# A change to a kernel

A Trainium2 kernel in Tile. Each change is traced through the code before it is run; then its result is given, and at the end why.

## The inputs

From the reference program:

~~~python
kernel_name = 'mk_recurrent_d2_jaxref_r8_4f5700'
~~~

The reference program's inputs, by name, type and shape:

~~~text
L0_attn_x: float32 [16, 256, 128]
L0_attn_Wq: float32 [128, 512]
L0_attn_Wk: float32 [128, 512]
L0_attn_Wv: float32 [128, 128]
L0_attn_Wg: float32 [128, 128]
L0_attn_Wgk1: float32 [128, 16]
L0_attn_Wgk2: float32 [16, 512]
L0_attn_bgk2: float32 [512]
L0_attn_Wo: float32 [128, 128]
L0_attn_gnw: float32 [32]
L0_ffn_Wg: float32 [8, 128]
L0_ffn_W1: float32 [8, 512, 128]
L0_ffn_b1: float32 [8, 512]
L0_ffn_Wo: float32 [128, 256]
L0_ffn_bo: float32 [128]
L1_attn_w_qkv: float32 [128, 384]
L1_attn_w_proj: float32 [128, 128]
L1_ffn_router_w: float32 [16, 128]
L1_ffn_router_bias: float32 [16]
L1_ffn_bank_mag: float32 [16, 128, 256]
L1_ffn_bank_freq: float32 [16, 128, 256]
L1_ffn_bank_phase: float32 [16, 256]
L1_ffn_bank_down: float32 [16, 256, 128]
L1_ffn_norm_w: float32 [128]
~~~

## The kernel

This version passes the check below. Parts that the changes do not touch are left out, as marked.

~~~python
import itertools
import math
from contextlib import ExitStack
import concourse.bass as bass
# ... lines 5 to 11 stand in the diff
AF = mybir.ActivationFunctionType
ALU = mybir.AluOpType
AX = mybir.AxisListType
PSUM = bass.MemoryType.PSUM
P = 128
D = 128
SEQ = 256
CH = 64
BT = 512
NTL = BT // P
NSQ = BT // SEQ
GH, DK, DV = 4, 128, 32
LOW = 16
E0, H0 = 8, 256
AH, AD = 16, 8
E1, H1 = 16, 256
CPB = 8
CP0 = 4
NCH1 = E1 * H1 // P
NT32 = 4096 // P
SLT0 = (2 * 4096 + E0 * (P - 1)) // P
# ... lines 33 to 40 stand in the diff
NEG = -3.0e38
INV2PI = 1.0 / (2.0 * math.pi)
TWOPI = 6.283185
MAGIC = 12582912.0
LN_EXP = "natural_log_exp_and_others"
TRIG = "silu_and_others"
def bc(ap, shape):
    return ap.to_broadcast(shape)
def ib(ap, n):
    s = list(ap.shape)
    return ap.unsqueeze(len(s)).to_broadcast(s + [n])
# ... lines 52 to 59 left out
):
    nc = tc.nc
    NT = x.shape[0]
    NB = NT // BT
    cst = ctx.enter_context(tc.tile_pool(name="cst", bufs=1, side="left"))
    xv = x.rearrange("(b t p) d -> b p t d", p=P, t=NTL)
    ov = out.rearrange("(b t p) d -> b p t d", p=P, t=NTL)
    xs = [cst.tile([P, NTL, D], F32, tag=f"x{b}", name=f"x{b}") for b in range(NB)]
# ... lines 68 to 74 stand in the diff
    sb_wq = w0p.tile([P, GH * DK], F32, name="sb_wq")
    sb_wk = w0p.tile([P, GH * DK], F32, name="sb_wk")
    sb_wvg = w0p.tile([P, 2 * D], F32, name="sb_wvg")
    sb_wgk1 = w0p.tile([P, GH * 32], F32, name="sb_wgk1")
    sb_wgk2 = w0p.tile([P, DK], F32, name="sb_wgk2")
    sb_wo = w0p.tile([P, D], F32, name="sb_wo")
# ... lines 81 to 103 left out
    ident = cst.tile([P, P], F32, name="ident")
    make_identity(nc, ident)
    upper = cst.tile([P, P], F32, name="upper")
    make_upper_triangular(nc, upper, val=1.0, diag=True)
    causal = cst.tile([P, P], F32, name="causal")
    make_causal_mask(nc, causal, mask_val=NEG)
    rev = cst.tile([P, 16], F32, name="rev")
    nc.gpsimd.iota(rev, pattern=[[-1, 16]], base=16, channel_multiplier=0, allow_small_or_imprecise_dtypes=True)
    enum = cst.tile([P, 16], F32, name="enum")
    nc.gpsimd.iota(enum, pattern=[[1, 16]], base=0, channel_multiplier=0, allow_small_or_imprecise_dtypes=True)
    hmask = cst.tile([P, 4], F32, name="hmask")
    nc.vector.tensor_reduce(
        hmask, ident.rearrange("p (r j d) -> p j r d", r=4, j=4), AX.XY, ALU.add
    )
    one16 = cst.tile([P, 1], F32, name="one16")
# ... lines 119 to 124 stand in the diff
    nc.gpsimd.memset(rmask, 1.0)
    nc.gpsimd.memset(rmask[:, 0 : 2 * BT : CH], 0.0)
    blk = w0p.tile([P, P], F32, name="blk")
    nc.gpsimd.memset(blk, 0.0)
    for h in range(GH):
        nc.gpsimd.memset(blk[h * DV : (h + 1) * DV, h * DV : (h + 1) * DV], 1.0 / DV)
    rm32 = cst.tile([P, E1 * NT32], F32, name="rm32")
    nc.gpsimd.memset(rm32, 1.0)
    nc.gpsimd.memset(rm32[:, 0 : E1 * NT32 : NT32], 0.0)
    ups = cst.tile([P, P], F32, name="ups")
    make_upper_triangular(nc, ups, val=1.0, diag=False)
# ... lines 136 to 147 left out
    padrows = [cst.tile([P, slt], F32, name=f"padrow{lay}") for lay, slt in ((0, SLT0), (1, SLT))]
    dram = ctx.enter_context(tc.tile_pool(name="dram", bufs=1, space=bass.MemoryType.DRAM))
    pad = cst.tile([P, DX], F32, name="pad")
    nc.vector.memset(pad, 0.0)
    xsds, yds, fills = [], [], []
    for lay, slt in ((0, SLT0), (1, SLT)):
        xsds.append(dram.tile([slt * P, DX], F32, name=f"xsd{lay}"))
        yds.append(dram.tile([2 * 4096 + slt * P, D], F32, name=f"yd{lay}"))
# ... lines 156 to 158 left out
    SYNC = mybir.DependencyInfo(mybir.DependencyClass.Sync, mybir.DependencyReason.DATA)
    bank = dram.tile([E1, P, WROW], F32, name="bank")
# ... lines 161 to 173 left out
    def rsqrt_(out_, var, mul, eps):
        nc.gpsimd.tensor_scalar(out_, var, mul, eps, ALU.mult, ALU.add)
        nc.gpsimd.tensor_tensor(out_, out_, mhalf[:, : out_.free_size()], ALU.pow)
    def layernorm_T(pool, ps, xb, xnT, xn):
        mv = pool.tile([P, NTL, 2], F32, tag="mv", name="mv")
        for t in range(NTL):
            st = pool.tile([P, 6], F32, tag="st", name="st")
            nc.vector.bn_stats(st, xb[:, t, :])
            nc.vector.bn_aggr(mv[:, t, :], st)
        rs = pool.tile([P, NTL], F32, tag="rs", name="rs")
        rsqrt_(rs, mv[:, :, 1], 1.0, 1e-5)
        pt = ps.tile([P, NTL, P], F32, tag="ps", name="pt")
        for t in range(NTL):
            nc.vector.tensor_scalar(
                xn[:, t, :], xb[:, t, :], mv[:, t, 0:1], rs[:, t : t + 1], ALU.subtract, ALU.mult
            )
            nc.tensor.transpose(pt[:, t, :], xn[:, t, :], ident)
        nc.scalar.copy(xnT, pt.rearrange("p t k -> p (t k)"))
    def top_one(pool, s, ne, oh, m):
        nc.vector.tensor_reduce(m, s, AX.X, ALU.max)
        cand = pool.tile([P, NT32, ne], F32, tag="rt_c", name="rt_c")
        nc.vector.tensor_tensor(cand, s, ib(m, ne), ALU.is_equal)
        nc.vector.tensor_tensor(
            cand, cand, bc(rev[:, 16 - ne : 16].unsqueeze(1), [P, NT32, ne]), ALU.mult
        )
# ... lines 199 to 205 stand in the diff
        tv1 = pool.tile([P, NT32], F32, tag="rt_t1", name="rt_t1")
        tv2 = pool.tile([P, NT32], F32, tag="rt_t2", name="rt_t2")
        ohs = [pool.tile([P, NT32, ne], F32, tag=f"rt_oh{c}", name=f"rt_oh{c}") for c in range(2)]
        if lay == 0:
            nc.vector.tensor_reduce(tv1, sc, AX.X, ALU.max)
            nc.vector.tensor_tensor(sc, sc, ib(tv1, ne), ALU.subtract)
            nc.scalar.activation(sc, sc, AF.Exp)
# ... lines 213 to 220 stand in the diff
            nc.vector.tensor_scalar(w1_, w1_, 1e-9, None, ALU.add)
            nc.vector.reciprocal(w2_, w1_)
            nc.vector.tensor_tensor(w1_, tv1, w2_, ALU.mult)
            nc.vector.tensor_tensor(w2_, tv2, w2_, ALU.mult)
        else:
            nc.vector.tensor_tensor(w2_, tv2, tv1, ALU.subtract)
            nc.scalar.activation(w2_, w2_, AF.Exp)
            nc.vector.tensor_scalar(w1_, w2_, 1.0, None, ALU.add)
            nc.vector.reciprocal(w1_, w1_)
            nc.vector.tensor_tensor(w2_, w2_, w1_, ALU.mult)
        yield
        msk = pool.tile([P, ne, NT32], F32, tag="rt_c", name="msk")
        nc.vector.tensor_tensor(msk.rearrange("p e n -> p n e"), ohs[0], ohs[1], ALU.add)
        cin = pool.tile([P, ne, NT32], F32, tag="rt_cin", name="cin")
        nc.vector.tensor_tensor_scan(
# ... lines 236 to 245 stand in the diff
        inc = pool.tile([P, ne], F32, tag="rt_inc", name="rt_inc")
        nc.vector.tensor_tensor_scan(inc, ones[:, :ne], nt, 0.0, ALU.mult, ALU.add)
        base = pool.tile([P, ne], F32, tag="rt_base", name="rt_base")
# ... lines 249 to 257 stand in the diff
        for c in range(2):
            nc.vector.tensor_tensor(ohs[c], slot.rearrange("p e n -> p n e"), ohs[c], ALU.mult)
            dsf = pool.tile([P, NT32], F32, tag="rt_d", name="rt_d")
            nc.vector.tensor_reduce(dsf, ohs[c], AX.X, ALU.add)
            di = cst.tile([P, NT32], I32, tag=f"rt_di{c}", name=f"rt_di{lay}{c}")
            nc.vector.tensor_copy(di, dsf)
            dst.append(di)
        yield
        ge = pool.tile([P, slt, ne], F32, tag="rt_ge", name="rt_ge")
# ... lines 267 to 281 left out
        yield
        for c in range(2):
            for b in range(NB):
                nc.gpsimd.tensor_copy(xnx[b][:, :, D:DX], ext[:, c, b * NTL : (b + 1) * NTL, :])
                for t in range(NTL):
                    put = nc.gpsimd.indirect_dma_start(
                        out=xsd, out_offset=bass.IndirectOffsetOnAxis(ap=dst[c][:, b * NTL + t : b * NTL + t + 1], axis=0),
                        in_=xnx[b][:, t, :], in_offset=None,
                    )
# ... lines 291 to 297 stand in the diff
        got = nc.sync.dma_start(xg, xsds[lay][j0 * P : (j0 + n) * P, :].rearrange("(j p) d -> p j d", p=P))
        for put in puts[lay]:
            tc.add_manual_dep(got.ins, put.name, SYNC, reason="rows in slots")
        if after is not None:
            tc.add_manual_dep(got.ins, after, SYNC, reason="behind the gated blocks")
# ... lines 303 to 317 stand in the diff
            r0 = c * 4096 + b * BT
            got = nc.sync.dma_start(gg[:, c], yds[lay][r0 : r0 + BT, :].rearrange("(t p) d -> p t d", p=P))
            for give in gives[lay]:
                tc.add_manual_dep(got.ins, give.name, SYNC, reason="results in rows")
        return gg
    def tile_expert(emap, j, ne):
        return nc.values_load(
            emap[0:1, j : j + 1], engines=[mybir.EngineType.SP], min_val=0, max_val=ne - 1,
            skip_runtime_bounds_check_because="clamped to the experts",
        )
    sc1 = cst.tile([P, NT32, E1], F32, name="sc1")
    emap0 = cst.tile([1, SLT0], I32, name="emap0")
    emap1 = cst.tile([1, SLT], I32, name="emap1")
    w1p = ctx.enter_context(tc.tile_pool(name="wl1", bufs=1, side="left"))
    sb_wr = w1p.tile([P, E1], F32, name="sb_wr")
# ... lines 333 to 338 stand in the diff
        hp = cg.enter_context(tc.tile_pool(name="ghp", bufs=2, side="right"))
        rt = cg.enter_context(tc.tile_pool(name="grt", bufs=1, side="right"))
        p2 = cg.enter_context(tc.tile_pool(name="gp2", bufs=2, space=PSUM))
        ps = cg.enter_context(tc.tile_pool(name="gps", bufs=3, space=PSUM))
        pa = cg.enter_context(tc.tile_pool(name="gpa", bufs=1, space=PSUM))
# ... lines 344 to 349 left out
        held, vcopies = {}, []
        sc0 = rt.tile([P, NT32, E0], F32, name="sc0")
        def scores(b, w, out_, ne, bias=None):
            pl = ps.tile([P, NTL, ne], F32, tag="ps", name="plg")
            for t in range(NTL):
                nc.tensor.matmul(pl[:, t, :], xnTs[b][:, t * P : (t + 1) * P], w, start=True, stop=True)
            o = out_[:, b * NTL : (b + 1) * NTL, :]
            if bias is None:
                nc.scalar.copy(o, pl)
            else:
                nc.vector.tensor_tensor(o, pl, bc(bias.unsqueeze(1), [P, NTL, ne]), ALU.add)
        def decays(b):
            xnT, s_sb = xnTs[b], s_sbs[b]
            p_low = ps.tile([P, BT], F32, tag="ps", name="p_low")
# ... lines 364 to 419 left out
            pv = ps.tile([P, NTL, D], F32, tag="ps", name="pv")
# ... lines 421 to 423 left out
            pg = ps.tile([P, BT], F32, tag="ps", name="pg")
# ... lines 425 to 433 left out
        def mixed(b):
            qg, kk, kg, v, sg, s_sb = held.pop(b)
            po = pa.tile([P, BT], F32, tag="po", name="po")
            for s in range(NSQ):
                for t in (2 * s, 2 * s + 1):
                    pA = ps.tile([P, GH, P], F32, tag="ps", name="pA")
# ... lines 440 to 443 left out
                pf = ps.tile([P, GH, P], F32, tag="ps", name="pf0")
# ... lines 445 to 466 left out
            sq = wk_.tile([P, BT], F32, tag="sq", name="sq")
            nc.scalar.activation(sq, po, AF.Square)
            pss = ps.tile([P, BT], F32, tag="ps", name="pss")
# ... lines 470 to 472 left out
            yT = wk_.tile([P, BT], F32, tag="sq", name="yT")
# ... lines 474 to 476 left out
            p_s = ps.tile([P, NTL, D], F32, tag="ps", name="p_s")
# ... lines 478 to 481 left out
        def experts0():
            for j0 in range(0, SLT0, CP0):
                n = min(CP0, SLT0 - j0)
                xg, di = slots_in(hp, "xg0", 0, j0, n, vcopies[min(FIRST + j0 * SPAN // SLT0, len(vcopies) - 1)].name)
                wts, nbs = [], []
                for j in range(j0, j0 + n):
                    reg = tile_expert(emap0, j, E0)
                    wt = hp.tile([P, 2 * H0], F32, tag="wt0", name="wt0", bufs=5)
# ... lines 490 to 494 left out
                pt = ps.tile([P, CP0, P], F32, tag="ps", name="pxt0")
# ... lines 496 to 501 left out
                for i0 in range(0, n, 2):
                    m = min(2, n - i0)
                    pf = p2.tile([P, 2, 4, P], F32, tag="p2", name="pf0")
# ... lines 505 to 525 left out
                    gts.append(gt)
                    yield
                pe = ps.tile([P, CP0, D], F32, tag="ps", name="pe0")
                for i in range(n):
                    for c in range(2):
                        nc.tensor.matmul(
                            pe[:, i, :], gts[i // 2][:, i % 2, c, :], sb_wo0[:, c, :], start=(c == 0), stop=(c == 1)
                        )
# ... lines 534 to 555 stand in the diff
            yield
        def gated():
            for b in range(NB + 1):
                both = [decays(b)] if b < NB else []
                both += [mixed(b - 1)] if b else []
                while both:
                    for g in list(both):
                        if next(g, both) is both:
                            both.remove(g)
                        else:
                            yield
        for _ in norms(0):
# ... lines 568 to 571 left out
        tiles = experts0()
        main = gated()
        for _ in main:
            for _ in range(2):
                if next(first, tiles) is tiles:
                    break
            done = len(vcopies) - 1 - FIRST
            if done >= 0:
                for _ in range(PACE):
                    next(tiles, None)
        for _ in first:
            pass
        for _ in tiles:
# ... lines 585 to 604 stand in the diff
        for name, c0_ in (("q", 0), ("k", D)):
            wa = kp.tile([P, 4, 32], F32, name=f"w{name}a")
            wb = kp.tile([P, 4, 32], F32, name=f"w{name}b")
            for w_, lo, n_, w0 in ((wa, 0, 24, c0_), (wb, 0, 8, c0_ + 12 * AD)):
                nc.vector.memset(w_, 0.0)
                nc.vector.tensor_copy(
                    w_[:, :, lo : lo + n_], sb_wqkv[:, w0 : w0 + 4 * n_].rearrange("p (s r) -> p s r", s=4)
                )
            sb_wqk.append((wa.rearrange("p s r -> p (s r)"), wb.rearrange("p s r -> p (s r)")))
        (wqA, wqB), (wkA, wkB) = sb_wqk
        mrow = kp.tile([P, 4], F32, name="mrow")
        nc.vector.tensor_reduce(
            mrow, ident.rearrange("p (s r) -> p r s", s=4)[:, 24:28, :], AX.X, ALU.add
        )
        qmask = kp.tile([P, 4], F32, name="qmask")
        nc.vector.tensor_tensor(qmask[:, 0:3], hmask[:, 0:3], mrow[:, 0:3], ALU.add)
        nc.vector.tensor_tensor(qmask[:, 3:4], hmask[:, 0:1], mrow[:, 3:4], ALU.add)
        identb = kp.tile([P, P], BF16, name="identb")
        nc.vector.tensor_copy(identb, ident)
# ... lines 624 to 630 stand in the diff
            nc.vector.memset(ng, 0.0)
            negms.append(ng)
        for i in range(2):
            va = kp.tile([P, NTL, 4, 32], F32, name=f"va{i}")
            vb = kp.tile([P, NTL, 4, 32], F32, name=f"vb{i}")
            nc.gpsimd.memset(va, 1.0)
            nc.gpsimd.memset(vb, 1.0)
            vas.append(va)
            vbs.append(vb)
        def attention():
            NQ = NT32
            kept, qms, prs, yxs, ys, yTs, mxs = ({} for _ in range(7))
            def setup(b):
                xnT = xnTs[b]
                qT, kT = [None, None], [None, None]
                km = wk_.tile([P, 3, BT], F32, tag="km", name="km")
                kept[b] = (qT, kT, km, vas[b % 2], vbs[b % 2])
                def q_part(i, w_):
                    pq = ps.tile([P, BT], F32, tag="ps", name="pq1")
# ... lines 650 to 652 left out
                def k_part(i, w_):
                    pk = ps.tile([P, BT], F32, tag="ps", name="pk1")
                    nc.tensor.matmul(pk, w_, xnT, start=True, stop=True)
                    kT[i] = wk_.tile([P, BT], F32, tag=f"kT{i}", name=f"kT{i}")
# ... lines 657 to 661 left out
                    pv = ps.tile([P, NTL, D], F32, tag="ps", name="pv1")
# ... lines 663 to 675 left out
            def scores_q(i, u, kt):
                b, t = i // NTL, i % NTL
                qT, kT, km, _, _ = kept[b]
                qi = t % 2
                tq = slice(t * P, (t + 1) * P)
                tk = slice((t - qi + kt) * P, (t - qi + kt + 1) * P)
                diag = kt == qi
                S = pS.tile([P, 2, 4, P], F32, tag="S", name="Sq")
# ... lines 684 to 689 stand in the diff
                        out_, rhs = (
                            (S[:, c, 0:3, :], km[r, :, tk]) if part == 0 else (S[:, c, 3, :], kT[1][r, tk])
                        )
                        nc.tensor.matmul(out_, qT[part][r, tq], rhs, start=not diag, stop=True, skip_group_check=True)
                    yield
                ng = negms[i % 3][:, 2 * u : 2 * u + 2, 24:28]
                if diag and qi:
                    mxs[u] = wk_.tile([P, 2, 4], F32, tag="mx", name="mx", bufs=4)
                    nc.vector.tensor_reduce(mxs[u], S, AX.X, ALU.max, negate=True)
                else:
                    nc.vector.tensor_reduce(ng, S, AX.X, ALU.max, negate=True)
                    if qi:
                        nc.vector.tensor_tensor(ng, ng, mxs.pop(u), ALU.min)
            def scores_k(i, u, kt, after):
                b, t = i // NTL, i % NTL
                _, kT, _, _, _ = kept[b]
                qi, qm = t % 2, qms[i]
                if kt not in prs.setdefault(i, {}):
                    prs[i][kt] = wk_.tile([P, 4, 4, P], F32, tag="pr", name="pr", bufs=3)
# ... lines 709 to 732 stand in the diff
                    gens = [g for g in gens if next(g, g) is not g]
            def queries(i):
                b, t = i // NTL, i % NTL
                tq = slice(t * P, (t + 1) * P)
                ng = negms[i % 3].rearrange("p s r -> p (s r)")
                pq = ps.tile([P, 2, P], F32, tag="ps", name="pqm")
                nc.tensor.matmul(pq, ng, ident2, start=True, stop=False, skip_group_check=True)
                nc.tensor.matmul(pq[:, 0, :], wqA, xnTs[b][:, tq], start=False, stop=True, skip_group_check=True)
                nc.tensor.matmul(pq[:, 1, :], wqB, xnTs[b][:, tq], start=False, stop=True, skip_group_check=True)
                qm = wk_.tile([P, 4, P], F32, tag="qm", name="qm")
# ... lines 743 to 747 left out
            def weighted(i):
                b, t = i // NTL, i % NTL
                _, _, _, va, vb = kept[b]
                qi, pr = t % 2, prs.pop(i)
# ... lines 752 to 764 left out
            def normed(i):
                b, t = i // NTL, i % NTL
                yt = yxs.pop(i)
                pt = ps.tile([P, 4, P], F32, tag="ps", name="pyt1")
# ... lines 769 to 780 left out
            def turned(b):
                yf = ys.pop(b).rearrange("p t j s d -> p t (j s d)")
                pt = ps.tile([P, NTL, P], F32, tag="ps", name="pyT1")
                for t in range(NTL):
                    nc.tensor.transpose(pt[:, t, :], yf[:, t, :], ident)
                yTs[b] = wk_.tile([P, NTL, P], F32, tag="yT", name="yT1", bufs=1)
                nc.scalar.copy(yTs[b], pt)
            def projected(b):
                yT = yTs.pop(b)
                p_s = ps.tile([P, NTL, D], F32, tag="ps", name="p_s1")
# ... lines 791 to 796 stand in the diff
                fill = []
                if 0 <= i - 1 < NQ:
                    fill.append(lambda i=i: queries(i - 1))
                if 0 <= i - 3 < NQ:
                    fill.append(lambda i=i: weighted(i - 3))
                if 0 <= i - 4 < NQ:
                    fill.append(lambda i=i: normed(i - 4))
                if i >= 8 and i % NTL == 0:
                    fill.insert(0, lambda i=i: turned(i // NTL - 2))
                if i >= 8 and i % NTL == 1:
                    fill.insert(0, lambda i=i: projected(i // NTL - 2))
                if i % NTL == 2 and i // NTL + 1 < NB:
                    pend = setup(i // NTL + 1)
                    fill += [pend.pop(0) for _ in range(2)]
                if i % NTL == 3 and i // NTL + 1 < NB:
                    fill += pend
                if i < NQ + 2:
                    qi = i % 2
# ... lines 815 to 821 stand in the diff
                        for f in fill[:k]:
                            yield 0, f
                        del fill[:k]
                for f in fill:
# ... lines 826 to 897 stand in the diff
                        nc.tensor.matmul(
                            pe[:, i - i0, :], ths[i // 2][:, 2 * (i % 2) + c, :],
                            wts[i][:, 2 * H1 + c * D : 2 * H1 + (c + 1) * D], start=(c == 0), stop=(c == 1),
                        )
# ... lines 902 to 974 stand in the diff
    a = {k: np.asarray(v) for k, v in i.items()}
    arr = {
        "x": a["L0_attn_x"].reshape(-1, D),
        "wq": a["L0_attn_Wq"],
        "wk": a["L0_attn_Wk"],
        "wvg": np.concatenate([a["L0_attn_Wv"], a["L0_attn_Wg"]], axis=1),
        "wgk1": a["L0_attn_Wgk1"],
        "wgk2b": np.concatenate([a["L0_attn_Wgk2"], a["L0_attn_bgk2"][None, :]], axis=0),
# ... lines 983 to 1015 left out
~~~

## The check

Each version is built for the chip and then run in the instruction-level simulator with its race detector on. The run must end, and the outputs must be finite and agree with the reference within bounds. A version can fail by a data race, a semaphore race, a deadlock, NaN or inf, wrong values, a read of memory that it has not written, or a refusal by the build. The simulator fills memory that was never written with NaN and refuses most reads of bytes that still belong to an earlier tile. Tile gives a tile its slot at its first write; tiles of one tag take their slots in the order in which the code first writes them, while other ready work may be reordered; a deadlock over slots is found when the kernel is built.

## Change 1, to the kernel above

~~~diff
--- before.py
+++ after.py
@@ -5,7 +5,7 @@
 import concourse.tile as tile
 from concourse import mybir
 from concourse._compat import with_exitstack
-from concourse.masks import make_causal_mask, make_identity, make_upper_triangular
+from concourse.masks import make_causal_mask, make_identity, make_lower_triangular, make_upper_triangular
 F32 = mybir.dt.float32
 I32 = mybir.dt.int32
 BF16 = mybir.dt.bfloat16
@@ -33,8 +33,7 @@
 SLT = (2 * 4096 + E1 * (P - 1)) // P
 DX = D + 2
 WROW = 2 * H1 + 2 * D + 2
-AHEAD = 9
-FILL = 3
+FILL = 2
 FIRST = 2
 SPAN = 5
 PACE = 1
@@ -68,7 +67,7 @@
     xnx = [cst.tile([P, NTL, DX], F32, tag=f"xnx{b}", name=f"xnx{b}") for b in range(NB)]
     xns = [t[:, :, 0:D] for t in xnx]
     xnTs = [cst.tile([P, BT], F32, tag=f"xnT{b}", name=f"xnT{b}") for b in range(NB)]
-    s_sbs = xns
+    s_sbs = [t.rearrange("p (t d) -> p t d", t=NTL) for t in xnTs]
     nc.sync.dma_start(xs[0], xv[0])
     c0 = ctx.enter_context(ExitStack())
     w0p = c0.enter_context(tc.tile_pool(name="wl0", bufs=1, side="right"))
@@ -119,6 +118,8 @@
     nc.vector.tensor_reduce(one16, ident.rearrange("p (s r) -> p r s", s=4)[:, LOW : LOW + 1, :], AX.X, ALU.add)
     eps5 = cst.tile([P, 1], F32, name="eps5")
     nc.gpsimd.memset(eps5, 1e-5)
+    eps6 = cst.tile([P, 1], F32, name="eps6")
+    nc.gpsimd.memset(eps6, 1e-6)
     mhalf = cst.tile([P, 16], F32, name="mhalf")
     nc.gpsimd.memset(mhalf, -0.5)
     rmask = w0p.tile([P, 2 * BT], F32, name="rmask")
@@ -199,7 +200,7 @@
         cm = pool.tile([P, NT32], F32, tag="rt_m", name="rt_m")
         nc.vector.tensor_reduce(cm, cand, AX.X, ALU.max)
         nc.vector.tensor_tensor(oh, cand, ib(cm, ne), ALU.is_equal)
-    def route(pool, ps, sc, ne, slt, lay, emap):
+    def route(pool, ps, sc, ne, slt, lay, emap, tag="ps"):
         xsd = xsds[lay]
         w_ = pool.tile([P, 2, NT32], F32, tag="rt_w", name="rt_w")
         w1_, w2_ = w_[:, 0, :], w_[:, 1, :]
@@ -213,8 +214,10 @@
             nc.vector.tensor_reduce(tv1, sc, AX.X, ALU.add)
             nc.vector.reciprocal(tv1, tv1)
             nc.vector.tensor_tensor(sc, sc, ib(tv1, ne), ALU.mult)
+        yield
         top_one(pool, sc, ne, ohs[0], tv1)
         nc.vector.scalar_tensor_tensor(sc, ohs[0], -2.0 if lay == 0 else NEG, sc, ALU.mult, ALU.add)
+        yield
         top_one(pool, sc, ne, ohs[1], tv2)
         if lay == 0:
             nc.vector.tensor_tensor(w1_, tv1, tv2, ALU.add)
@@ -236,10 +239,11 @@
             cin.rearrange("p e n -> p (e n)"), rm32[:, : ne * NT32], msk.rearrange("p e n -> p (e n)"), 0.0,
             ALU.mult, ALU.add,
         )
-        pc = ps.tile([P, ne], F32, tag="ps", name="pc")
+        pc = ps.tile([P, ne], F32, tag=tag, name="pc")
         nc.tensor.matmul(pc, ones, cin[:, :, NT32 - 1], start=True, stop=True)
         cnt = pool.tile([P, ne], F32, tag="rt_cnt", name="rt_cnt")
         nc.vector.tensor_copy(cnt, pc)
+        yield
         nt = pool.tile([P, ne], F32, tag="rt_nt", name="rt_nt")
         nc.vector.tensor_scalar(nt, cnt, 63.5, 1.0 / P, ALU.add, ALU.mult)
         nc.vector.tensor_scalar(nt, nt, MAGIC, MAGIC, ALU.add, ALU.subtract)
@@ -249,9 +253,10 @@
         nc.vector.tensor_tensor(base, inc, nt, ALU.subtract)
         nc.vector.tensor_scalar(base, base, float(P), None, ALU.mult)
         nc.vector.tensor_tensor(cin, cin, msk, ALU.subtract)
-        rk = ps.tile([P, ne, NT32], F32, tag="ps", name="rk")
+        rk = ps.tile([P, ne, NT32], F32, tag=tag, name="rk")
         nc.tensor.matmul(rk, ups, msk, start=True, stop=False)
         nc.tensor.matmul(rk, ones, cin, start=False, stop=True)
+        yield
         slot = pool.tile([P, ne, NT32], F32, tag="rt_cin", name="slot")
         nc.vector.tensor_tensor(slot, rk, ib(base, NT32), ALU.add)
         dst = []
@@ -291,7 +296,10 @@
                     tc.declare_no_dep(put.ins, group=f"puts{lay}", reason="rows of different slots")
                     tc.add_to_no_dep_group(f"puts{lay}", put.ins)
                     puts[lay].append(put.ins)
-                yield
+                    if lay and t % 2:
+                        yield
+                if not lay:
+                    yield
     puts, gives = ([], []), ([], [])
     def slots_in(pool, tag, lay, j0, n, after=None):
         xg = pool.tile([P, n, DX], F32, tag=tag, name=tag)
@@ -303,15 +311,14 @@
         di = pool.tile([P, n], I32, tag=tag + "i", name=tag + "i")
         nc.vector.tensor_tensor(di, xg[:, :, D], padrows[lay][:, j0 : j0 + n], ALU.add)
         return xg, di
-    def slots_out(og, di, lay, n):
-        for i in range(n):
-            give = nc.gpsimd.indirect_dma_start(
-                out=yds[lay], out_offset=bass.IndirectOffsetOnAxis(ap=di[:, i : i + 1], axis=0),
-                in_=og[:, i, :], in_offset=None,
-            )
-            tc.declare_no_dep(give.ins, group=f"gives{lay}", reason="results of different rows")
-            tc.add_to_no_dep_group(f"gives{lay}", give.ins)
-            gives[lay].append(give.ins)
+    def slot_out(og, di, lay, i):
+        give = nc.gpsimd.indirect_dma_start(
+            out=yds[lay], out_offset=bass.IndirectOffsetOnAxis(ap=di[:, i : i + 1], axis=0),
+            in_=og[:, i, :], in_offset=None,
+        )
+        tc.declare_no_dep(give.ins, group=f"gives{lay}", reason="results of different rows")
+        tc.add_to_no_dep_group(f"gives{lay}", give.ins)
+        gives[lay].append(give.ins)
     def results(pool, lay, b, tag="gg"):
         gg = pool.tile([P, 2, NTL, D], F32, tag=tag, name="gg")
         for c in range(2):
@@ -333,6 +340,15 @@
     sb_br = w1p.tile([P, E1], F32, name="sb_br")
     nc.sync.dma_start(sb_wr, wr)
     nc.gpsimd.dma_start(sb_br, br.partition_broadcast(P))
+    sb_wqkv = w1p.tile([P, 3 * D], F32, name="sb_wqkv")
+    sb_wproj = w1p.tile([P, D], F32, name="sb_wproj")
+    sb_nw = w1p.tile([P, D], F32, name="sb_nw")
+    nc.sync.dma_start(sb_wqkv, wqkv)
+    wpa = wproj[0 : 12 * AD, :].rearrange("(s j d) c -> j s d c", s=4, d=AD)
+    for j in range(3):
+        nc.sync.dma_start(sb_wproj[32 * j : 32 * j + 32, :], wpa[j])
+    nc.sync.dma_start(sb_wproj[96:P, :], wproj[12 * AD :, :])
+    nc.gpsimd.dma_start(sb_nw, normw.partition_broadcast(P))
     with ExitStack() as cg:
         big = cg.enter_context(tc.tile_pool(name="gbig", bufs=2, side="right"))
         wk_ = cg.enter_context(tc.tile_pool(name="gwk", bufs=2, side="right"))
@@ -534,22 +550,9 @@
                 og = hp.tile([P, CP0, D], F32, tag="og0", name="og0")
                 nc.vector.tensor_tensor(og[:, :n, :], pe[:, :n, :], bc(sb_bo.unsqueeze(1), [P, n, D]), ALU.add)
                 nc.vector.tensor_tensor(og[:, :n, :], og[:, :n, :], ib(xg[:, :, D + 1], D), ALU.mult)
-                slots_out(og, di, 0, n)
+                for i in range(n):
+                    slot_out(og, di, 0, i)
                 yield
-        def combine(b):
-            gg = results(rt, 0, b)
-            acc = hp.tile([P, NTL, D], F32, tag="acc", name="acc", bufs=1)
-            nc.vector.tensor_tensor(acc, gg[:, 0], gg[:, 1], ALU.add)
-            sl = hp.tile([P, NTL, D], F32, tag="sl", name="sl", bufs=1)
-            nc.scalar.activation(sl, acc, AF.Exp, scale=-1.0)
-            nc.scalar.activation(sl, sl, AF.Ln, bias=1.0)
-            nc.scalar.activation(sl, sl, AF.Exp, scale=-1.0)
-            nc.vector.tensor_tensor(sl, sl, acc, ALU.mult)
-            nc.vector.tensor_tensor(sl, sl, s_sbs[b], ALU.mult)
-            nc.vector.tensor_tensor(xs[b], xs[b], sl, ALU.add)
-            layernorm_T(wk_, ps, xs[b], xnTs[b], xns[b])
-            scores(b, sb_wr, sc1, E1, sb_br)
-            yield
         def norms(b):
             layernorm_T(wk_, ps, xs[b], xnTs[b], xns[b])
             scores(b, sb_wg0, sc0, E0)
@@ -585,20 +588,8 @@
             pass
         for i, copy_ in enumerate(late):
             tc.add_manual_dep(copy_.ins, vcopies[3 + i // 2].name, SYNC, reason="after the loads")
-        for b in range(NB):
-            for _ in combine(b):
-                pass
     c0.close()
     scale = 1.0 / math.sqrt(AD)
-    sb_wqkv = w1p.tile([P, 3 * D], F32, name="sb_wqkv")
-    sb_wproj = w1p.tile([P, D], F32, name="sb_wproj")
-    sb_nw = w1p.tile([P, D], F32, name="sb_nw")
-    nc.sync.dma_start(sb_wqkv, wqkv)
-    wpa = wproj[0 : 12 * AD, :].rearrange("(s j d) c -> j s d c", s=4, d=AD)
-    for j in range(3):
-        nc.sync.dma_start(sb_wproj[32 * j : 32 * j + 32, :], wpa[j])
-    nc.sync.dma_start(sb_wproj[96:P, :], wproj[12 * AD :, :])
-    nc.gpsimd.dma_start(sb_nw, normw.partition_broadcast(P))
     with ExitStack() as c1:
         kp = c1.enter_context(tc.tile_pool(name="l1keep", bufs=1))
         sb_wqk = []
@@ -624,7 +615,11 @@
         mq = kp.tile([P, P], BF16, name="mq")
         nc.vector.tensor_copy(mq, causal)
         ident2 = bc(ident.unsqueeze(1), [P, 2, P])
-        mq = bc(mq.unsqueeze(1), [P, 4, P])
+        causT = kp.tile([P, P], F32, name="causT")
+        make_lower_triangular(nc, causT, val=NEG, diag=False)
+        mk = kp.tile([P, P], BF16, name="mk")
+        nc.vector.tensor_copy(mk, causT)
+        mq, mk = (bc(m.unsqueeze(1), [P, 4, P]) for m in (mq, mk))
         negms, vas, vbs = [], [], []
         for i in range(3):
             ng = kp.tile([P, 4, 32], F32, name=f"negm{i}")
@@ -684,6 +679,7 @@
                 if diag:
                     for c in range(2):
                         nc.tensor.matmul(S[:, c], identb, mq, start=True, stop=False, skip_group_check=True)
+                yield
                 for part in range(2):
                     for c in range(2):
                         r = slice(32 * (2 * u + c), 32 * (2 * u + c) + 32)
@@ -709,24 +705,30 @@
                 pr = prs[i][kt][:, 2 * u : 2 * u + 2]
                 tk = slice((t - qi + kt) * P, (t - qi + kt + 1) * P)
                 S = pS.tile([P, 2, 4, P], F32, tag="S", name="Sk")
+                adds = kt == qi and not busy["experts"]
+                if adds:
+                    for c in range(2):
+                        nc.tensor.matmul(S[:, c], identb, mk, start=True, stop=False, skip_group_check=True)
+                yield
                 for part in range(2):
                     for c in range(2):
                         r = slice(32 * (2 * u + c), 32 * (2 * u + c) + 32)
                         j = slice(0, 3) if part == 0 else slice(3, 4)
                         nc.tensor.matmul(
-                            S[:, c, j, :], kT[part][r, tk], qm[r, j, :], start=True, stop=True, skip_group_check=True
+                            S[:, c, j, :], kT[part][r, tk], qm[r, j, :], start=not adds, stop=True,
+                            skip_group_check=True,
                         )
                     yield
                 def exps():
                     nc.scalar.activation(pr, S, AF.Exp, scale=scale)
-                    if kt == qi:
+                    if kt == qi and not adds:
                         pr_ = pr.rearrange("p s j q -> p (s j) q")
                         nc.gpsimd.affine_select(
                             pr_, pr_, pattern=[[0, 8], [1, P]], compare_op=ALU.is_ge, fill=0.0, base=0,
                             channel_multiplier=-1,
                         )
                 after.append(exps)
-            def scores(i, i2, u, kt, after):
+            def both(i, i2, u, kt, after):
                 gens = [scores_q(i, u, kt)] if i < NQ else []
                 gens += [scores_k(i2, 1 - u, kt, after)] if 0 <= i2 < NQ else []
                 while gens:
@@ -791,6 +793,7 @@
                 for t in range(NTL):
                     nc.tensor.matmul(p_s[:, t, :], yT[:, t, :], sb_wproj, start=True, stop=True)
                 nc.scalar.copy(s_sbs[b], p_s)
+                done.add(b)
             for f in setup(0):
                 yield 0, f
             for i in range(NQ + 6):
@@ -815,7 +818,7 @@
                     units = [(u, kt) for kt in range(qi, -1, -1) for u in range(2)]
                     for n, (u, kt) in enumerate(units):
                         after = []
-                        yield 0, lambda: scores(i, i - 2, u, kt, after)
+                        yield 0, lambda: both(i, i - 2, u, kt, after)
                         for f in after:
                             yield 1, f
                         k = -(-len(fill) // (len(units) - n))
@@ -826,72 +829,120 @@
                     yield 0, f
                 qms.pop(i - 2, None)
                 yield 2, None
-        def experts(tiles, regs, fill):
-            j0 = tiles[0]
-            xg, di = slots_in(hp, "xg", 1, j0, len(tiles))
-            wts, vs, ths = [], [], []
-            xgTs = []
-            for i0 in range(0, len(tiles), 4):
-                n4 = min(4, len(tiles) - i0)
+        def combined(b):
+            gg = results(cmb, 0, b)
+            acc = cmb.tile([P, NTL, D], F32, tag="acc", name="acc", bufs=2)
+            nc.vector.tensor_tensor(acc, gg[:, 0], gg[:, 1], ALU.add)
+            sl = cmb.tile([P, NTL, D], F32, tag="sl", name="sl", bufs=2)
+            nc.scalar.activation(sl, acc, AF.Exp, scale=-1.0)
+            nc.scalar.activation(sl, sl, AF.Ln, bias=1.0)
+            nc.scalar.activation(sl, sl, AF.Exp, scale=-1.0)
+            nc.vector.tensor_tensor(acc, acc, s_sbs[b], ALU.mult)
+            yield
+            nc.vector.tensor_tensor(sl, sl, acc, ALU.mult)
+            nc.vector.tensor_tensor(xs[b], xs[b], sl, ALU.add)
+            mv = cmb.tile([P, NTL, 2], F32, tag="mv", name="mv", bufs=2)
+            for t in range(NTL):
+                st = cmb.tile([P, 6], F32, tag="st", name="st", bufs=2)
+                nc.vector.bn_stats(st, xs[b][:, t, :])
+                nc.vector.bn_aggr(mv[:, t, :], st)
+            rs = cmb.tile([P, NTL], F32, tag="rs", name="rs", bufs=2)
+            nc.scalar.activation(rs, mv[:, :, 1], AF.Ln, bias=eps5)
+            nc.scalar.activation(rs, rs, AF.Exp, scale=-0.5)
+            yield
+            pt = pf_.tile([P, NTL, P], F32, tag="pf", name="pt1")
+            for t in range(NTL):
+                nc.vector.tensor_scalar(
+                    xns[b][:, t, :], xs[b][:, t, :], mv[:, t, 0:1], rs[:, t : t + 1], ALU.subtract, ALU.mult
+                )
+                nc.tensor.transpose(pt[:, t, :], xns[b][:, t, :], ident)
+            nc.scalar.copy(xnTs[b], pt.rearrange("p t k -> p (t k)"))
+            yield
+            pl = pf_.tile([P, NTL, E1], F32, tag="pf", name="plg1")
+            for t in range(NTL):
+                nc.tensor.matmul(pl[:, t, :], xnTs[b][:, t * P : (t + 1) * P], sb_wr, start=True, stop=True)
+            nc.vector.tensor_tensor(
+                sc1[:, b * NTL : (b + 1) * NTL, :], pl, bc(sb_br.unsqueeze(1), [P, NTL, E1]), ALU.add
+            )
+            yield
+        def slots(j0, n):
+            wts = []
+            for j in range(j0, j0 + n):
+                reg = tile_expert(emap1, j, E1)
+                wt = hp.tile([P, WROW], F32, tag="wt", name="wt", bufs=CPB + 1)
+                nc.sync.dma_start(wt, bank[bass.ds(reg, 1)].rearrange("e p w -> p (e w)"))
+                wts.append(wt)
+            xg = hp.tile([P, n, DX], F32, tag="xg", name="xg")
+            got = nc.sync.dma_start(xg, xsds[1][j0 * P : (j0 + n) * P, :].rearrange("(j p) d -> p j d", p=P))
+            for put in puts[1]:
+                tc.add_manual_dep(got.ins, put.name, SYNC, reason="rows in slots")
+            return wts, xg
+        def experts(j0, n, wts, xg, fill):
+            vs, ths, xgTs = [], [], []
+            for i0 in range(0, n, 4):
+                n4 = min(4, n - i0)
                 pt = pf_.tile([P, 4, P], F32, tag="pf", name="pxt")
                 for i in range(n4):
                     nc.tensor.transpose(pt[:, i, :], xg[:, i0 + i, 0:D], ident)
                 xgT = hp.tile([P, 4, P], F32, tag="xgT", name="xgT", bufs=3)
                 nc.scalar.copy(xgT[:, 0:n4, :], pt[:, 0:n4, :])
                 xgTs.append(xgT)
-                fill(1)
-            for i, j in enumerate(tiles):
-                wt = hp.tile([P, WROW], F32, tag="wt", name="wt", bufs=CPB + 1)
-                nc.sync.dma_start(wt, bank[bass.ds(regs[j], 1)].rearrange("e p w -> p (e w)"))
-                wts.append(wt)
-            for i0 in range(0, len(tiles), 2):
-                n2 = min(2, len(tiles) - i0)
+                if i0 == 0:
+                    fill(1)
+            for i0 in range(0, n, 2):
+                m = 2 * min(2, n - i0)
                 pf = pf_.tile([P, 4, P], F32, tag="pf", name="pf")
-                for k in range(2 * n2):
+                for k in range(m):
                     i, c = i0 + k // 2, k % 2
                     nc.tensor.matmul(
                         pf[:, k, :], wts[i][:, c * P : (c + 1) * P], xgTs[i // 4][:, i % 4, :], start=True, stop=True
                     )
                 z = hp.tile([P, 4, P], F32, tag="z", name="z", bufs=2)
-                n = 2 * n2
-                nc.scalar.activation(z[:, :n, :], pf[:, :n, :], AF.Abs)
-                nc.scalar.activation(z[:, :n, :], z[:, :n, :], AF.Exp, scale=-1.0)
-                nc.scalar.activation(z[:, :n, :], z[:, :n, :], AF.Ln, bias=1.0)
-                nc.vector.scalar_tensor_tensor(z[:, :n, :], pf[:, :n, :], 0.0, z[:, :n, :], ALU.max, ALU.add)
+                nc.scalar.activation(z[:, :m, :], pf[:, :m, :], AF.Abs)
+                nc.scalar.activation(z[:, :m, :], z[:, :m, :], AF.Exp, scale=-1.0)
+                nc.scalar.activation(z[:, :m, :], z[:, :m, :], AF.Ln, bias=1.0)
+                fill(1)
+                nc.vector.scalar_tensor_tensor(z[:, :m, :], pf[:, :m, :], 0.0, z[:, :m, :], ALU.max, ALU.add)
                 v = hp.tile([P, 4, P], F32, tag="v", name="vt", bufs=CPB // 2 + 1)
-                for k in range(n):
-                    nc.vector.tensor_scalar(
-                        v[:, k, :], z[:, k, :], INV2PI, wts[i0 + k // 2][:, WROW - 2 + k % 2 : WROW - 1 + k % 2],
-                        ALU.mult, ALU.add,
+                for i in range(m // 2):
+                    ks = slice(2 * i, 2 * i + 2)
+                    nc.vector.scalar_tensor_tensor(
+                        v[:, ks, :], z[:, ks, :], INV2PI, ib(wts[i0 + i][:, WROW - 2 :], P), ALU.mult, ALU.add
                     )
-                nc.vector.tensor_scalar(z[:, :n, :], v[:, :n, :], MAGIC, MAGIC, ALU.add, ALU.subtract)
-                nc.vector.tensor_tensor(v[:, :n, :], v[:, :n, :], z[:, :n, :], ALU.subtract)
+                nc.vector.tensor_scalar(z[:, :m, :], v[:, :m, :], MAGIC, MAGIC, ALU.add, ALU.subtract)
+                nc.vector.tensor_tensor(v[:, :m, :], v[:, :m, :], z[:, :m, :], ALU.subtract)
                 vs.append(v)
-                fill(FILL)
+                fill(FILL - 1)
             nc.scalar.preload_act_table_set(TRIG)
-            for i0 in range(0, len(tiles), 2):
-                n = 2 * min(2, len(tiles) - i0)
+            for i0 in range(0, n, 2):
+                m = 2 * min(2, n - i0)
                 pm = pf_.tile([P, 4, P], F32, tag="pf", name="pm")
-                for k in range(n):
+                for k in range(m):
                     i, c = i0 + k // 2, k % 2
                     nc.tensor.matmul(
                         pm[:, k, :], wts[i][:, H1 + c * P : H1 + (c + 1) * P], xgTs[i // 4][:, i % 4, :],
                         start=True, stop=True,
                     )
                 th = hp.tile([P, 4, P], F32, tag="th", name="th", bufs=CPB // 2 + 1)
-                nc.scalar.activation(th[:, :n, :], pm[:, :n, :], AF.Tanh)
+                nc.scalar.activation(th[:, :m, :], pm[:, :m, :], AF.Tanh)
                 ths.append(th)
                 fill(1, False)
-            for i0 in range(0, len(tiles), 2):
-                n = 2 * min(2, len(tiles) - i0)
+            for i0 in range(0, n, 2):
+                m = 2 * min(2, n - i0)
+                v = vs[i0 // 2]
+                nc.scalar.activation(v[:, :m, :], v[:, :m, :], AF.Sin, scale=TWOPI)
+            nc.scalar.preload_act_table_set(LN_EXP)
+            fill(1)
+            for i0 in range(0, n, 2):
+                m = 2 * min(2, n - i0)
                 v, th = vs[i0 // 2], ths[i0 // 2]
-                nc.scalar.activation(v[:, :n, :], v[:, :n, :], AF.Sin, scale=TWOPI)
-                nc.vector.tensor_tensor(th[:, :n, :], th[:, :n, :], v[:, :n, :], ALU.mult)
-            nc.scalar.preload_act_table_set(LN_EXP)
-            og = hp.tile([P, len(tiles), D], F32, tag="og", name="og", bufs=1)
-            for i0 in range(0, len(tiles), 4):
-                n4 = min(4, len(tiles) - i0)
-                fill(2)
+                nc.vector.tensor_tensor(th[:, :m, :], th[:, :m, :], v[:, :m, :], ALU.mult)
+            di = hp.tile([P, n], I32, tag="xgi", name="xgi")
+            nc.vector.tensor_tensor(di, xg[:, :, D], padrows[1][:, j0 : j0 + n], ALU.add)
+            og = hp.tile([P, n, D], F32, tag="og", name="og", bufs=1)
+            for i0 in range(0, n, 4):
+                n4 = min(4, n - i0)
+                fill(1)
                 pe = pf_.tile([P, 4, D], F32, tag="pf", name="pe1")
                 for i in range(i0, i0 + n4):
                     for c in range(2):
@@ -902,73 +953,87 @@
                 nc.vector.tensor_tensor(
                     og[:, i0 : i0 + n4, :], pe[:, 0:n4, :], ib(xg[:, i0 : i0 + n4, D + 1], D), ALU.mult
                 )
-            slots_out(og, di, 1, len(tiles))
-        def finish(b):
-            gg = results(wk_, 1, b, "km")
-            acc = wk_.tile([P, NTL, D], F32, tag="qT0", name="acc1")
+                given.extend((og, di, i) for i in range(i0, i0 + n4))
+        def give(k):
+            for og, di, i in given[:k]:
+                slot_out(og, di, 1, i)
+            del given[:k]
+        def finished(b):
+            gg = results(hp, 1, b, "xg")
+            yield
+            acc = hp.tile([P, NTL, D], F32, tag="v", name="acc1", bufs=CPB // 2 + 1)
             nc.vector.tensor_tensor(acc, gg[:, 0], gg[:, 1], ALU.add)
-            sq = wk_.tile([P, NTL, D], F32, tag="kT0", name="sq1")
-            nc.vector.tensor_tensor(sq, acc, acc, ALU.mult)
-            ss = wk_.tile([P, NTL], F32, tag="ss", name="ss1")
-            nc.vector.tensor_reduce(ss, sq, AX.X, ALU.add)
-            rs = wk_.tile([P, NTL], F32, tag="rso", name="rso1")
-            rsqrt_(rs, ss, 1.0 / D, 1e-6)
+            sq = hp.tile([P, NTL, D], F32, tag="th", name="sq1", bufs=CPB // 2 + 1)
+            ss = hp.tile([P, NTL], F32, tag="ss", name="ss1")
+            for t in range(NTL):
+                nc.scalar.activation(sq[:, t, :], acc[:, t, :], AF.Square, accum_out=ss[:, t : t + 1])
+            nc.scalar.activation(ss, ss, AF.Ln, bias=eps6, scale=1.0 / D)
+            nc.scalar.activation(ss, ss, AF.Exp, scale=-0.5)
+            yield
             for t in range(NTL):
                 nc.vector.scalar_tensor_tensor(
-                    acc[:, t, :], acc[:, t, :], rs[:, t : t + 1], sb_nw, ALU.mult, ALU.mult
+                    acc[:, t, :], acc[:, t, :], ss[:, t : t + 1], sb_nw, ALU.mult, ALU.mult
                 )
             nc.scalar.activation(sq, acc, AF.Exp, scale=-1.0)
             nc.scalar.activation(sq, sq, AF.Ln, bias=1.0)
             nc.scalar.activation(sq, sq, AF.Exp, scale=-1.0)
             nc.vector.tensor_tensor(acc, acc, s_sbs[b], ALU.mult)
+            yield
             nc.vector.tensor_tensor(sq, sq, acc, ALU.mult)
             nc.vector.tensor_tensor(sq, xs[b], sq, ALU.add)
             nc.sync.dma_start(ov[b], sq)
-        rt = c1.enter_context(ExitStack())
-        rtp = rt.enter_context(tc.tile_pool(name="rt1", bufs=1))
-        rps = rt.enter_context(tc.tile_pool(name="rt1ps", bufs=2, space=PSUM))
-        with tc.manual_schedule(engines={mybir.EngineType.Activation, mybir.EngineType.PE}):
-            nc.scalar.preload_act_table_set(LN_EXP)
-            for _ in route(rtp, rps, sc1, E1, SLT, 1, emap1):
-                pass
-            rt.close()
-            wk_ = c1.enter_context(tc.tile_pool(name="l1wk", bufs=2))
-            hp = c1.enter_context(tc.tile_pool(name="l1h", bufs=2))
-            pS = c1.enter_context(tc.tile_pool(name="l1pS", bufs=2, space=PSUM))
-            ps = c1.enter_context(tc.tile_pool(name="l1ps", bufs=1, space=PSUM))
-            pp = c1.enter_context(tc.tile_pool(name="l1pp", bufs=1, space=PSUM))
-            pf_ = c1.enter_context(tc.tile_pool(name="l1pf", bufs=2, space=PSUM))
-            pieces = attention()
-            ahead = []
-            def fill(n, exps=True):
-                k = 0
-                while k < n:
-                    kind, f = ahead.pop() if ahead else next(pieces, (3, None))
-                    if kind == 3:
-                        return False
-                    if kind == 1 and not exps:
-                        ahead.append((kind, f))
-                        return True
-                    if f is not None:
-                        f()
-                    k += kind == 0
-                return True
-            steps = 0
-            while steps < AHEAD:
-                kind, f = next(pieces)
+            yield
+        def staged(gens, ready=lambda b: True):
+            gens, live, b = list(gens), [], 0
+            while gens or live:
+                if gens and ready(b):
+                    live.append(gens.pop(0))
+                    b += 1
+                live = [g for g in live if next(g, g) is not g]
+                yield
+        wk_ = c1.enter_context(tc.tile_pool(name="l1wk", bufs=2))
+        pS = c1.enter_context(tc.tile_pool(name="l1pS", bufs=2, space=PSUM))
+        ps = c1.enter_context(tc.tile_pool(name="l1ps", bufs=1, space=PSUM))
+        pp = c1.enter_context(tc.tile_pool(name="l1pp", bufs=1, space=PSUM))
+        pf_ = c1.enter_context(tc.tile_pool(name="l1pf", bufs=2, space=PSUM))
+        pieces, ahead, given, busy, done = attention(), [], [], {"experts": False}, set()
+        def fill(n, exps=True):
+            k = 0
+            while k < n:
+                give(1)
+                kind, f = ahead.pop() if ahead else next(pieces, (3, None))
+                if kind == 3:
+                    return False
+                if kind == 1 and not exps:
+                    ahead.append((kind, f))
+                    return True
                 if f is not None:
                     f()
-                steps += kind == 2
-            regs = [None] * SLT
-            for j0 in range(0, SLT, CPB):
-                tiles = list(range(j0, min(j0 + CPB, SLT)))
-                for j in tiles:
-                    regs[j] = tile_expert(emap1, j, E1)
-                experts(tiles, regs, fill)
-            while fill(1):
+                k += kind == 0
+            return True
+        ET = mybir.EngineType
+        with tc.manual_schedule(engines={ET.Activation, ET.PE, ET.DVE, ET.SP}):
+            nc.scalar.preload_act_table_set(LN_EXP)
+            with tc.tile_pool(name="cmb", bufs=1) as cmb:
+                for i, _ in enumerate(staged([combined(b) for b in range(NB)])):
+                    if i >= 4:
+                        fill(4)
+                for _ in route(cmb, pf_, sc1, E1, SLT, 1, emap1, "pf"):
+                    fill(2)
+            hp = c1.enter_context(tc.tile_pool(name="l1h", bufs=2))
+            batches = [(j0, min(CPB, SLT - j0)) for j0 in range(0, SLT, CPB)]
+            busy["experts"] = True
+            got = slots(*batches[0])
+            for k, (j0, n) in enumerate(batches):
+                experts(j0, n, *got, fill)
+                if k + 1 < len(batches):
+                    got = slots(*batches[k + 1])
+            give(len(given))
+            ends = staged([finished(b) for b in range(NB)], lambda b: b in done)
+            while fill(3):
+                next(ends, None)
+            for _ in ends:
                 pass
-            for b in range(NB):
-                finish(b)
 _OUT = ((16, 256, 128), "float32")
 def _laid_out(i):
     import numpy as np
~~~

### Trace

1. Hunks in order.
   - Import of `make_lower_triangular`; `AHEAD` removed; `FILL` 3→2.
   - `s_sbs` becomes a view of `xnTs` instead of `xns`.
   - `eps6` is added.
   - `route` gains a `tag` argument and four yields; its `pc` and `rk` tiles take that tag. Layer 1 puts yield every second `t`.
   - `slots_out` becomes `slot_out`.
   - The `sb_wqkv`, `sb_wproj` and `sb_nw` loads move earlier, into the same pool `w1p`.
   - `combine` becomes the staged generator `combined`, with pool `cmb` and PSUM tag `pf`.
   - `mk` is added; `scores_k` masks by matmul when experts are not busy, else by `affine_select`.
   - `done.add(b)` is added; `experts` is split into `slots` and `experts`; a `given` queue appears.
   - `finish` becomes `finished` in `hp` tags; DVE and SP join the manual schedule.

2. `s_sbs` aliasing. Does a write of `s_sbs[b]` destroy an `xnTs[b]` still needed? In `combined`, `acc * s_sbs[b]` stands in stage 1 and `nc.scalar.copy(xnTs[b], ...)` in stage 3, so the read precedes the overwrite. In attention, `projected(0)` is emitted at i=9. The last `queries` of block 0 is query 3, emitted at i=4, and `setup(0)` is earlier still. For b=7, `projected` comes at i=37, the last trip of `range(NQ + 6)`, and query 31 at i=32. Both views are of one tile, so Tile orders the accesses. In layer 0 the use of `s_sb` inside `decays` and `mixed` is left out, so nothing is claimed there.

3. Layer 0 `route` yields. The visible yields before were 3 plus 16 for the puts; now they are 23. Main takes two per step, so about 12 steps are needed instead of 10. Could `experts0` start before all puts are in `puts[0]`? It starts at `len(vcopies) >= 3`. The number of yields in `decays` and `mixed` and the lines before the loop are left out. This stays an open risk, not a finding.

4. PSUM. `pS` has 2 slots of [P,2,4,P] fp32, 4 KiB each: 4 banks. `ps` takes 1, `pp` 1, `pf_` 2, totalling 8, the limit. `cmb` and `route` use tag `pf` in `pf_`: `pt` is 2 KiB, `pl` 256 B, `rk` 16×32×4 = 2 KiB. Each fits one bank, so no ninth bank arises from visible lines. Lines 267 to 281 of `route` are left out.

5. `combined` slots. Eight generators; generator b does stage 1 at step b, stage 3 at b+2. `staged` steps older ones first. `acc` and `sl` (bufs 2) are written in stage 1 and last read in stage 2: at step 2, generator 1 reads before generator 2 wants a third slot. `mv` and `rs` live over stages 2 and 3, two slots, same order. `gg` has one slot and dies in stage 1. In-order DVE therefore never waits on a later line.

6. Is attention fed too early? Fills begin at step 4; block 0's `xnTs` is written at step 2. `setup(1)` is requested from attention trip 2, after all of `setup(0)` and trips 0 and 1, over a dozen pieces at four per step. By then step 6 or so has passed, and block 1 was written at step 3. Fills during `combined` total 8×4 = 32, reaching roughly trip 4 or 5, while all eight blocks are done by step 10. Closed by `if i >= 4`.

7. Mask. `scores_k` has keys on partitions and queries on the free axis; forbidden entries are key > query, strictly lower. `make_lower_triangular(nc, causT, val=NEG, diag=False)` gives that. Each `S[:, c]` is 4×128×4 = 2 KiB, one bank. The mask matmul has `start=True` over the bank and the score parts `start=not adds`, so they accumulate; the Trainium skill's PSUM page says a matmul without the first flag adds where the bit is set. -3e38 plus a score stays finite, and the exponential is 0. `adds` is local to the generator, so `exps` chooses the matching path even when `busy` flips later.

8. `experts` slots. SLT = 10224 // 128 = 79: nine batches of 8 and one of 7. `wt` has 9 slots; `slots` for k+1 is emitted after `experts(k)`, so SP waits only for earlier PE and DVE lines. `xg` has 2. Does `og` with `bufs=1` deadlock on deferred stores? At the end of a batch 4 are queued, `fill(1)` gives one, 4 more are queued: 7 remain. The next batch calls `fill(1)`, then `fill(1)` and `fill(FILL - 1)` for four pairs: at least 9 `give(1)` before the next `og` write. `fill` gives before testing for exhausted pieces, so this holds late too. `xgi` has two slots, enough. `given.extend` follows the write of the named rows, and `slot_out` reads them after.

9. Table sets. Between `preload_act_table_set(TRIG)` and `LN_EXP` only `fill(1, False)` runs, which pushes kind 1 back into `ahead`. The Sin calls are all before `LN_EXP`; the added `fill(1)` comes after it.

10. New operands. `ib(wts[i0 + i][:, WROW - 2 :], P)` is [P,2,P], matching `v[:, ks, :]`; z·INV2PI plus the bias matches the old form. `bias=eps5` and `bias=eps6` are [P,1], memset at the top. Square with `accum_out` writes each column of `ss` before Ln reads it. GpSimd receives no new PSUM operand.

11. `finished`. `give(len(given))` precedes `ends`, so `results` sees all `gives[1]`. A generator starts only if `b in done`; `done` was rebound to `set()` before attention runs. `gg` in tag `xg` is 4096 B against 4160 B for `xg`, two slots, read one stage later. `acc` and `sq` live three stages against five slots; `ss` two stages, two slots. After `fill` returns False all eight blocks are in `done`, so `for _ in ends` terminates.

12. Space. `cmb` closes before `hp` opens, and its tiles (about 30 KiB) are less than `hp`, whose `wt` alone is 9×3080 B. `hp` gains only `ss`; `kp` gains 768 B; the moved weights stay in their pool. `gated`'s `hp` loses `acc` and `sl`.

13. Weighing. No printed line produces a fault. The riskiest new access is the deferred `slot_out` read of single-slot `og`, closed by `give(1)` at the top of each `fill` trip; next the `xnTs` alias, closed by the emission order of `queries` and `projected`. The remaining doubt is the layer 0 pacing and the left-out lines. The forecast is a pass.

Verdict before the run: it passes the check (chance of passing: 72 in 100).

### Result

The version passed the check. It also gave the right result on a Trainium2 chip.

## Why change 1 passed

A near version deadlocked:

~~~text
DeadlockException: Deadlock detected!
Tile sq1_9037 (needed by I-9039, InstActivation from kernel.py::965) is waiting for a slot of tag 'kT0' of pool 'l1wk' (bufs=2); all of that tag's slots are held by kT0_7844, kT0_8694.
Tile gg_9103 (needed by I-9104, InstDMACopy from kernel.py::326) is waiting for a slot of tag 'km' of pool 'l1wk' (bufs=2); all of that tag's slots are held by gg_9045, km_8507.
Tile Sk_9076 (needed by I-9077, InstMatmult from kernel.py::715) is waiting for a slot of tag 'S' of pool 'l1pS' (bufs=2); all of that tag's slots are held by Sk_9054, Sq_9071.
If the tiles on a line above must be live at the same time, raise bufs= for their tag or give some of them another tag.
[cut]
~~~

From that version to this one (the hunks that bear on the fault; 5 others are left out):

~~~diff
--- before.py
+++ after.py
@@ -792,4 +794,5 @@
                     nc.tensor.matmul(p_s[:, t, :], yT[:, t, :], sb_wproj, start=True, stop=True)
                 nc.scalar.copy(s_sbs[b], p_s)
+                done.add(b)
             for f in setup(0):
                 yield 0, f
@@ -956,10 +960,10 @@
             del given[:k]
         def finished(b):
-            gg = results(wk_, 1, b, "km")
-            yield
-            acc = wk_.tile([P, NTL, D], F32, tag="qT0", name="acc1")
+            gg = results(hp, 1, b, "xg")
+            yield
+            acc = hp.tile([P, NTL, D], F32, tag="v", name="acc1", bufs=CPB // 2 + 1)
             nc.vector.tensor_tensor(acc, gg[:, 0], gg[:, 1], ALU.add)
-            sq = wk_.tile([P, NTL, D], F32, tag="kT0", name="sq1")
-            ss = wk_.tile([P, NTL], F32, tag="ss", name="ss1")
+            sq = hp.tile([P, NTL, D], F32, tag="th", name="sq1", bufs=CPB // 2 + 1)
+            ss = hp.tile([P, NTL], F32, tag="ss", name="ss1")
             for t in range(NTL):
                 nc.scalar.activation(sq[:, t, :], acc[:, t, :], AF.Square, accum_out=ss[:, t : t + 1])
@@ -980,9 +984,10 @@
             nc.sync.dma_start(ov[b], sq)
             yield
-        def staged(gens, lag=1):
-            gens, live = list(gens), []
+        def staged(gens, ready=lambda b: True):
+            gens, live, b = list(gens), [], 0
             while gens or live:
-                if gens:
+                if gens and ready(b):
                     live.append(gens.pop(0))
+                    b += 1
                 live = [g for g in live if next(g, g) is not g]
                 yield
@@ -992,5 +997,5 @@
         pp = c1.enter_context(tc.tile_pool(name="l1pp", bufs=1, space=PSUM))
         pf_ = c1.enter_context(tc.tile_pool(name="l1pf", bufs=2, space=PSUM))
-        pieces, ahead, given, busy = attention(), [], [], {"experts": False}
+        pieces, ahead, given, busy, done = attention(), [], [], {"experts": False}, set()
         def fill(n, exps=True):
             k = 0
@@ -1025,5 +1030,5 @@
                     got = slots(*batches[k + 1])
             give(len(given))
-            ends = staged([finished(b) for b in range(NB)])
+            ends = staged([finished(b) for b in range(NB)], lambda b: b in done)
             while fill(3):
                 next(ends, None)
~~~

The weak place is the tail: `while fill(3):` still emits attention pieces while `next(ends, None)` emits `finished(b)`. ACT, PE, DVE and SP run in code order there, so a tile waiting for a slot blocks all that follows on its queue.

The near version drew the tail's tiles from attention's own tags in `wk_`: `km`, `qT0`, `kT0`. Its message shows `sq1_9037`, written by an activation, waiting for `kT0`, held by `kT0_7844` and `kT0_8694`, and `gg_9103` waiting for `km`, held by `gg_9045` and `km_8507`. Likely, the held `kT0` tiles are keys that later score matmuls must still read. Those matmuls need `S` slots, held by `Sk_9054` and `Sq_9071`; `Sk_9054` is freed by an `AF.Exp` on ACT, likely behind the blocked `sq1`. That would close the cycle.

This version takes `xg`, `v` and `th` from `hp`, whose earlier users are experts already emitted in full and older `finished` pieces, so only older instructions hold them. `lambda b: b in done`, set by `done.add(b)`, also keeps `finished(b)` behind `projected(b)`, which writes the `s_sbs[b]` it reads. The slot rule comes from the Tile rules in the check and the holders from the message; what still reads them is inferred from the code.

The trace in hindsight. Step 11 decided it: the `hp` slots, their lifetimes and the `b in done` gate. It did not name the contrast with attention's tags, and step 13 ranked the deferred `slot_out` read of `og` as riskiest instead.

The recounts hold: 79 tiles in ten batches, 7 stores left with at least 9 gives following, 32 fills during `combined`, 8 PSUM banks, 4096 B in a 4160 B slot.

Steps 3, 4 and 12 leaned on left-out lines, and the "over a dozen pieces" of step 6 rests on the unprinted list that `setup` returns. The passing run settles step 3's pacing doubt and the space doubts for this build.

To carry over. When a tail is interleaved with a pipeline that is still being emitted under a manual schedule, check that its tiles do not share pool tags with that pipeline, and that each tail piece is emitted after the piece that writes its input.
